# A change to a kernel

A Trainium2 kernel in raw Bass. Each change is traced through the code before it is run; then its result is given, and at the end why.

## The inputs

From the reference program:

~~~python
kernel_name = 'mk_flamingo_gated_d4_seqx_r8_5a9088'
~~~

The reference program's inputs, by name, type and shape:

~~~text
x: float32 [4, 512, 128]
ctx_1024: float32 [4, 77, 128]
mask_Bx1x1xS2_bk0: bool [4, 1, 1, 77]
mask_BxSxS2_bf0: bool [4, 512, 77]
g_xattn: float32 [4]
g_ffn: float32 [4]
L0_xattn_Wq: float32 [128, 128]
L0_xattn_bq: float32 [128]
L0_xattn_Wk: float32 [128, 128]
L0_xattn_bk: float32 [128]
L0_xattn_Wv: float32 [128, 128]
L0_xattn_bv: float32 [128]
L0_xattn_Wo: float32 [128, 128]
L0_xattn_bo: float32 [128]
L0_ffn_w1s: float32 [128, 512]
L0_ffn_w2s: float32 [128, 512]
L0_ffn_w3s: float32 [512, 128]
L0_ffn_W1: float32 [8, 128, 512]
L0_ffn_W2: float32 [8, 128, 512]
L0_ffn_W3: float32 [8, 512, 128]
L0_ffn_Wg: float32 [128, 8]
L1_xattn_Wq: float32 [128, 128]
L1_xattn_Wk: float32 [128, 128]
L1_xattn_Wv: float32 [128, 128]
L1_xattn_Wo: float32 [128, 128]
L1_xattn_rel_bias: float32 [16, 32]
L1_ffn_router_DE: float32 [128, 8]
L1_ffn_w1_eDF: float32 [8, 128, 352]
L1_ffn_w3_eDF: float32 [8, 128, 352]
L1_ffn_w2_eFD: float32 [8, 352, 128]
L1_ffn_ws1_DF: float32 [128, 352]
L1_ffn_ws3_DF: float32 [128, 352]
L1_ffn_ws2_FD: float32 [352, 128]
L2_xattn_wQ_w: float32 [1024, 128]
L2_xattn_wQ_b: float32 [1024]
L2_xattn_wK_w: float32 [1024, 128]
L2_xattn_wK_b: float32 [1024]
L2_xattn_wV_w: float32 [1024, 128]
L2_xattn_wV_b: float32 [1024]
L2_xattn_wOut_w: float32 [128, 1024]
L2_xattn_wOut_b: float32 [128]
L2_ffn_W_exp: float32 [128, 512]
L2_ffn_b_exp: float32 [512]
L2_ffn_up_weights: float32 [9, 256, 2, 2]
L2_ffn_up_bias: float32 [512]
L2_ffn_down_weights: float32 [9, 256, 2, 2]
L2_ffn_W_con: float32 [512, 128]
L2_ffn_b_con: float32 [128]
L2_ffn_down_bias: float32 [128]
L3_xattn_Wq: float32 [128, 128]
L3_xattn_Wkv: float32 [256, 128]
L3_xattn_Wout: float32 [128, 128]
L3_ffn_router_w: float32 [128, 16]
L3_ffn_gate_w: float32 [16, 128, 128]
L3_ffn_up_w: float32 [16, 128, 128]
L3_ffn_down_w: float32 [16, 128, 128]
~~~

## The kernel

This version passes the check below. Parts that the changes do not touch are left out, as marked.

~~~python
import numpy as np
import concourse.bass as bass
from concourse import mybir
from contextlib import ExitStack
P = 128
B, S, SK, D = 4, 512, 77, 128
TOKENS = B * S
TILES = TOKENS // P
QT = S // P
GROUPS = TILES // 4
BK = B * SK
HG = 8
UW = HG * SK
CHUNKS = tuple(min(c, UW - P) for c in range(0, UW, P))
# ... lines 15 to 19 left out
DELTAS = S + SK - 1
CHOICE_TILES = {0: TILES + 7, 1: TILES + 7, 3: TILES + 16}
# ... lines 22 to 28 stand in the diff
MASKED_L2 = -1e4
def relative_buckets():
    rp = np.arange(DELTAS) - (S - 1)
    half = BUCKETS // 2
    exact = half // 2
    dist = np.abs(rp)
    ratio = np.log(np.maximum(dist, 1).astype(np.float32) / np.float32(exact)).astype(np.float32)
    large = exact + (ratio / np.float32(np.log(128 / exact)) * np.float32(half - exact)).astype(np.int32)
    large = np.minimum(large, half - 1)
    return (rp > 0) * half + np.where(dist < exact, dist, large)
def shape_constants():
# ... lines 40 to 47 left out
    c["earlier"] = (np.arange(P)[:, None] < np.arange(P)[None, :]).astype(np.float32)
    c["bucket_hot"] = (np.arange(BUCKETS)[:, None] == relative_buckets()[None, ::-1]).astype(np.float32)
    j = np.arange(0, 16, 2, dtype=np.float32)
    inv = (np.float32(1.0) / np.power(np.float32(10000.0), j / np.float32(16))).astype(np.float32)
    freq = np.arange(S, dtype=np.float32)[None, :] * inv[:, None]
    cos, sin = np.cos(freq).astype(np.float32), np.sin(freq).astype(np.float32)
    c["rope_cos"] = np.tile(np.concatenate([cos, cos]), (8, 1))
    c["rope_sin"] = np.tile(np.concatenate([-sin, sin]), (8, 1))
# ... lines 56 to 69 stand in the diff
    f32, bf16, i32, u8 = mybir.dt.float32, mybir.dt.bfloat16, mybir.dt.int32, mybir.dt.uint8
    ALU, ACT, AX = mybir.AluOpType, mybir.ActivationFunctionType, mybir.AxisListType
    ds = bass.ds
    ctx = ExitStack()
    with ctx:
        ctx.enter_context(nc.allow_non_contiguous_dma(reason="small vectors and Toeplitz rows"))
        def sb(name, cols, dt=f32, parts=P):
            return ctx.enter_context(nc.sbuf_tensor(name, [parts, cols], dt))
# ... lines 78 to 81 left out
        region_a = sb("region_a", 9 * 1024 + 9 * 512)
# ... lines 83 to 88 left out
        earlier_less_1 = sb("earlier_less_1", P, bf16)
        ones_bf = sb("ones_bf", P, bf16)
# ... lines 91 to 143 left out
        NR = TILES * 16
# ... lines 145 to 153 stand in the diff
        expert_f = sb("expert_f", ROUTED_TILES[3])
        expert_of = sb("expert_of", ROUTED_TILES[0], i32)
        digits = sb("digits", ROUTED_TILES[3])
        up_fold = sb("up_fold", HID)
        down_fold = region_a[:, 9 * 1536 - HID:]
        zeros = y_out[0]
# ... lines 160 to 167 stand in the diff
            "phase_done", "keys_in", "values_in", "queries_in", "outs_in", "buckets_in", "loaded_rest", "zeros_set", "slots_zeroed", "kv_psum", "kT_ready",
            "rel_stored", "bias_first", "bias_loaded", "reloaded", "xn_ready", "xnT_psum", "xnT_sbuf", "qT_psum",
# ... lines 170 to 172 left out
            "logits_psum", "rank_psum", "hots_ready", "pos_ready", "weights_ready", "scattered", "scattered_second", "up_psum",
# ... lines 174 to 181 left out
        y_stored = [sem(f"y_stored{k}") for k in range(2)]
        def pairs(eng, n, body, first=1):
# ... lines 184 to 190 left out
        def exists(t, n):
            return 0 <= t < n if isinstance(t, int) else True
# ... lines 193 to 199 left out
        FFN = {0: dict(E=8, F=HID, act=ACT.Gelu), 1: dict(E=8, F=352, act=ACT.Silu),
# ... lines 201 to 212 left out
        for kind, l, part_ in phases:
# ... lines 214 to 216 left out
            barriers.append(before if joined else before + 1)
        UNIT = {0: 1, 1: 1, 3: 4}
        def group_range(kind, part, l):
            if kind == "dense":
                return range(GROUPS)
            first = GROUPS if l == 1 else GROUPS - 1
# ... lines 223 to 225 left out
        totals, at = {k: 0 for k in s}, []
# ... lines 227 to 284 left out
        scatters_before, n_scat = {}, 0
        for l in (0, 1, 3):
            scatters_before[l] = n_scat
            n_scat += TILES
        up_w = {0: region_a[:, 0:9 * 1024], 1: region_b[:, 0:9 * 704], 3: region_b[:, 0:16 * 256]}
        down_w = {0: region_a[:, 9 * 1024:9 * 1536], 1: region_b[:, 9 * 704:9 * 1088], 3: region_b[:, 4096:4096 + 16 * 128]}
        xnT_of = {0: region_c[:, 2880:2880 + TILES * P], 1: region_a[:, 3328:3328 + TILES * P],
                  2: region_a[:, 4096:4096 + TILES * P], 3: region_c[:, 0:TILES * P]}
        xn_of = {l: xn_all[:, :] for l in range(3)} | {3: keys[:, 2464:2464 + TILES * D]}
        LAG = {0: 4, 1: 4, 3: 4}
# ... lines 295 to 301 stand in the diff
        extra = {0: region_c[:, 0:2 * UW], 1: region_a[:, 6656:6656 + 2 * UW], 2: region_c[:, 0:2 * UW]}
        P_SLOTS = {l: [probs[0][:, :], probs[1][:, :], e[:, 0:UW], e[:, UW:2 * UW]] for l, e in extra.items()}
        P_SLOTS[3] = P_SLOTS[0][0:2]
        values = {0: region_b, 1: region_a[:, 9216:13312], 3: region_a}
        vw_keys = region_a[0:SK, 0:B * 16 * D]
# ... lines 307 to 320 left out
        def expert_loads(l, shared_names, names):
            F, E = FFN[l]["F"], FFN[l]["E"]
# ... lines 323 to 350 left out
        rest_loads += [
            (mask1_raw[:, :], d["mask1"].to_broadcast([P, BK])),
            (mask2[:, :].rearrange("p (t k) -> p t k", k=SK), d["mask2"].rearrange("(t p) k -> p t k", p=P)),
            (brow[0:1, D:2 * D], rows("L2_xattn_wOut_b")),
            (colk2[:, 0:8], d["L2_xattn_wQ_b"].rearrange("(c p) -> p c", p=P)),
# ... lines 356 to 364 stand in the diff
            1: [(ctxT[:, :], d["ctxT"])],
# ... lines 366 to 390 left out
        K_BANK = {0: 0, 1: 6, 3: 2}
# ... lines 392 to 403 stand in the diff
        down_T = region_a[:, 0:HID]
        down_result = keys[:, 4096:4096 + HID]
        block = ctx.enter_context(nc.Block())
        def experts_of(eng, l, t):
            E, U = FFN[l]["E"], UNIT[l]
            word = eng.value_load(expert_of[0:1, ds(t, 1)], min_val=0, max_val=E ** U - 1)
            return [(word // E ** i) % E if U > 1 else word for i in range(U)]
# ... lines 411 to 415 left out
        def _(sp):
# ... lines 417 to 425 left out
            for no, (kind, l, sub) in enumerate(phases):
                z = at[no]
                if kind == "keys" and l == 0:
# ... lines 429 to 431 left out
                    sp.dma_start(rel_dram.ap(), rel_by_delta).then_inc(s["rel_stored"], 16)
# ... lines 433 to 439 stand in the diff
                    if l == 0:
# ... lines 441 to 493 left out
                if kind == "routed":
                    U = UNIT[l]
# ... lines 496 to 505 stand in the diff
                            .then_inc(xin_loaded[k], 16)
                    def store(t, k):
                        sp.wait_ge(s["y_taken"], z["y_taken"] + t + 1)
                        sp.dma_start(sorted_rows(sorted_out[l], t), ffn_out[l][k][:, :].rearrange("p (a e) -> p a e", e=D))\
                            .then_inc(y_stored[k], 16)
                    for k in range(2):
                        load(0, k)
                    def body(i):
                        for k in range(2):
# ... lines 515 to 527 stand in the diff
                if kind == "combine":
                    for g in range(GROUPS):
# ... lines 530 to 546 left out
        def _(pe):
            mm, tr = nc.tensor.matmul, nc.tensor.transpose
            def keys_phase(l, z, before):
# ... lines 550 to 555 left out
                mm(bank(K_BANK[l], 0, BK), wk[:, :], ctxT[:, :], start=True, stop=True).then_inc(s["kv_psum"], 1)
# ... lines 557 to 568 left out
                if l == 0:
# ... lines 570 to 572 left out
                    mm(bank(1, 0, D), ones_row[0:1, :], brow[0:1, 0:D], start=False, stop=True).then_inc(s["rel_psum"], 1)
# ... lines 574 to 578 left out
                if l == 0:
                    pe.wait_ge(s["buckets_in"], 16 * len(bucket_loads))
                    mm(bank(6, 0, BANK, parts=16), rel_T[:, :], bucket_hot[:, 0:BANK], start=True, stop=True).then_inc(s["rel_psum"], 1)
                    mm(bank(7, 0, DELTAS - BANK, parts=16), rel_T[:, :], bucket_hot[:, BANK:DELTAS], start=True, stop=True)\
                        .then_inc(s["rel_psum"], 1)
            def last_keys():
                for n, w in enumerate((wk, wks)):
                    mm(bank(K_BANK[3] + n, 0, BK), w[:, :], ctxT[:, :], start=True, stop=True).then_inc(s["kv_psum"], 1)
# ... lines 587 to 595 left out
            def keys_phase2(z, before):
                pe.wait_ge(s["reloaded"], RELOADED_2)
                for j in range(16):
# ... lines 599 to 604 left out
                    mm(bank(j % 8, 0, BK), w[:, c * P:(c + 1) * P], ctxT[:, :], start=True, stop=True).then_inc(s["kv_psum"], 1)
# ... lines 606 to 640 left out
            def attention_phase(l, z, no):
                units = ATT[l]["units"]
                def normalised(t, k):
                    pe.wait_ge(s["xn_ready"], z["xn_ready"] + t + 1)
                    tr(bank(MIX, 0, D), xin[k][:, :], ident[:, :]).then_inc(s["xnT_psum"], 1)
# ... lines 646 to 727 left out
                def project(t):
                    pe.wait_ge(s["outT_sbuf"], z["outT_sbuf"] + t + 1)
                    o = bank(OUT, 384, 384 + D) if l == 3 else bank(MIX, 0, D)
                    if l == 3:
                        pe.wait_ge(s["out_scaled"], z["out_scaled"] + (t + 2 if exists(t + 1, TILES) else t + 1))
                        if 2 <= t < TILES - 2:
                            if t == 2:
# ... lines 735 to 742 stand in the diff
                        pe.wait_ge(s["x_new"], z["x_new"] + t + 1)
# ... lines 744 to 879 left out
            def router_phase(l, z):
# ... lines 881 to 885 left out
                for g in range(GROUPS):
# ... lines 887 to 893 left out
                        last = tr(bank(7 - g % 2, i * P, (i + 1) * P), xn_all[:, t * D:(t + 1) * D], ident[:, :])
# ... lines 895 to 904 stand in the diff
                pe.wait_ge(s["probs_ready"], z["probs_ready"])
# ... lines 906 to 921 left out
            def shared_steps(kind, part, l, z):
                F, E = FFN[l]["F"], FFN[l]["E"]
# ... lines 924 to 974 left out
            def routes_tail(l, z, up):
                W = TILES * 8
# ... lines 977 to 996 left out
            def routed_phase(l, z):
                F, U = FFN[l]["F"], UNIT[l]
# ... lines 999 to 1001 left out
                def normalised(t, k, first):
                    pe.wait_ge(xin_loaded[k], 16 * (z[f"xin_pairs{k}"] + (t - k) // 2 + 1) if isinstance(t, int)
# ... lines 1004 to 1008 left out
                    last.then_inc(s["xnT_psum"], 1)
# ... lines 1010 to 1031 left out
                pe.wait_ge(s["experts_ready"], EXPERTS_READY[l])
# ... lines 1033 to 1063 left out
        def _(act):
# ... lines 1065 to 1069 left out
            def repeat_context():
                run(repeated.rearrange("p (b h k) -> p b h k", b=B, k=SK),
                    ctxT[:, :].rearrange("p (b h k) -> p b h k", b=B, h=1).to_broadcast([P, B, HG, SK]), ACT.Copy).then_inc(s["repeated"], 1)
# ... lines 1073 to 1120 left out
            def attention_phase(l, z):
                units = ATT[l]["units"]
                def normalised(t, k):
                    act.wait_ge(s["xnT_psum"], z["xnT_psum"] + t + 1)
# ... lines 1125 to 1156 left out
                def layer_norm(t, k):
                    if t >= 2:
                        act.wait_ge(s["xnT_psum"], z["xnT_psum"] + t - 1)
# ... lines 1160 to 1239 left out
            def gate(l):
                act.wait_ge(s["hots_ready"], HOTS[l] + 1)
                run(r_m["kp"][:, :], r_m["m3"][:, :], ACT.Sigmoid).then_inc(s["gate_ready"], 1)
            def gate_rows(t):
# ... lines 1244 to 1246 left out
                run(rows_t, rows_t, ACT.Copy, scale=r_m["kp"][:, t:t + 1]).then_inc(s["gated"], 1)
            def router_phase(l, z, attention_z):
                if l == 3:
# ... lines 1250 to 1257 left out
                    run(r["prob"], r["prob"], ACT.Exp).then_inc(s["softmax_done"], 1)
                    return
                repeat_context()
                for g in range(GROUPS):
                    act.wait_ge(s["xnT_psum"], z["xnT_psum"] + g + 1)
# ... lines 1263 to 1299 left out
            def routed_phase(l, z):
                F, U = FFN[l]["F"], UNIT[l]
                n = ROUTED_TILES[l] // U
                x_T, y = ffn_inT[l], ffn_out[l]
                def normalised(t, k):
                    act.wait_ge(s["xnT_psum"], z["xnT_psum"] + t + 1)
# ... lines 1306 to 1311 left out
                def take_y(t, k, first_two):
                    act.wait_ge(s["y_psum"], z["y_psum"] + t + 1)
                    if not first_two:
                        act.wait_ge(y_stored[k], 16 * (z[f"y_pairs{k}"] + (t - k) // 2) if isinstance(t, int) else 16 * z[f"y_pairs{k}"] + (t - k) * 8)
# ... lines 1316 to 1345 left out
        def _(dve):
            tt, copy = nc.vector.tensor_tensor, nc.vector.tensor_copy
            links = [0]
            def link(instruction):
                links[0] += 1
                instruction.then_inc(s["dve_chain"], 1)
                dve.wait_ge(s["dve_chain"], links[0])
# ... lines 1353 to 1435 left out
            def keys_phase(l, z, before):
                if l == 2:
# ... lines 1438 to 1447 left out
                    copy(wq3[:, :, D - 1:D], colk2[:, 0:8].rearrange("p (c e) -> p c e", e=1)).then_inc(s["wq_ones"], 1)
                    for j in range(0, B * 4, 2):
# ... lines 1450 to 1452 left out
                        copy(vw_group(j), bank(j % 8, parts=SK).rearrange("p (i e) -> p i e", e=D)).then_inc(s["vw_taken_v"], 1)
# ... lines 1454 to 1465 left out
                if l == 0:
                    dve.wait_ge(s["keys_in"], 16 * len(key_loads))
                    tt(half_heads[:, :], heads8[:, 0:HG], heads8[:, HG:2 * HG], ALU.add).then_inc(s["half_heads_set"], 1)
                    dve.wait_ge(s["half_heads_set"], 1)
                    dve.wait_ge(s["outs_in"], 16 * len(out_loads))
                    copy(qT[0][:, :], cols[:, 2:3].to_broadcast([P, D])).then_inc(s["bv_ready"], 1)
# ... lines 1472 to 1493 left out
            def attention_phase(l, z):
                units = ATT[l]["units"]
                def normalised(t, k, first_two):
                    if not first_two:
                        dve.wait_ge(s["xnT_psum"], z["xnT_psum"] + t - 1)
# ... lines 1499 to 1502 left out
                def shift(t, h, p, first_ones):
# ... lines 1504 to 1528 left out
                    nc.vector.reduce_max(row_max[p][:, :].rearrange("p (a h) -> p a h", a=2), src, AX.X).then_inc(s["row_max_done"], 1)
                    dve.wait_ge(s["row_max_done"], z["row_max_done"] + u + 1)
                    tt(by_head(place), src, over_keys(row_max[p][:, :]), ALU.subtract).then_inc(s["scores_shifted"], 1)
                def top_of(t, h, p, first_ones):
# ... lines 1533 to 1536 left out
                    nc.vector.reduce_max(row_max[p][:, :].rearrange("p (a h) -> p a h", a=2), scores(p % 2), AX.X).then_inc(s["row_max_done"], 1)
# ... lines 1538 to 1545 left out
                def rotate(t, k):
# ... lines 1547 to 1551 left out
                    tt(qT[k][:, :], ropeA, ropeB, ALU.add).then_inc(s["qT_sbuf"], 1)
                def scale_out(t, k):
# ... lines 1554 to 1563 left out
                    tt(out_n[k][:, :].rearrange("p (h w) -> p h w", w=w - 1), o[:, :, 0:w - 1],
                       inv.to_broadcast([P, units * HG, w - 1]), ALU.mult).then_inc(s["out_scaled"], 1)
                def new_x(t, k):
                    dve.wait_ge(s["proj_psum"], z["proj_psum"] + t + 1)
                    y = bank(OUT, 384, 384 + D) if l == 3 else bank(OUT if l == 2 else MIX, 0, D)
                    if l == 0:
# ... lines 1570 to 1577 stand in the diff
                    normalise(t, xn_all[:, t * D + 1:(t + 1) * D], 1).then_inc(s["xn2_ready"], 1)
                if l == 2:
# ... lines 1580 to 1591 left out
                def body(i):
                    for k in range(2):
                        t = 2 * i + k
                        early = isinstance(t, int)
                        if l == 3:
# ... lines 1597 to 1602 left out
                            if exists(t - 1, TILES):
                                scale_out(t - 1, 1 - k)
# ... lines 1605 to 1621 stand in the diff
                            if exists(t + 1, TILES):
                                top_of(t + 1, 0, 2 - 2 * k, early and t == 0)
# ... lines 1624 to 1648 left out
                                second_norm(t - 3)
                for i in range(TILES // 2):
# ... lines 1651 to 1657 stand in the diff
                    second_norm(TILES - 3)
                scale_out(TILES - 1, 1)
                if l == 3:
# ... lines 1661 to 1667 stand in the diff
                    second_norm(TILES - 1)
            def router_phase(l, z):
                if l == 2:
                    return
# ... lines 1672 to 1678 stand in the diff
                choice_local(1)
                choice_bases(1)
                for c in range(2):
# ... lines 1682 to 1700 stand in the diff
                n = t1 - t0
                logit = half_of(r["logit"], h)[:, t0 * 16:t1 * 16]
                a, rev = r["a"][:, 0:n * 16], rc["rev"][:, 0:n * 16]
                top, best = half_tiles(r_m["m3" if c else "m1"], h)[:, t0:t1], r_m["m2"][:, 0:n]
                def over_n(ap):
                    return ap.rearrange("p (t e) -> p t e", e=1).to_broadcast([P, n, 16])
                if c:
                    first_hot = by_half_tile(hot_of(h, 0))[:, t0:t1, :]
                    link(nc.vector.scalar_tensor_tensor(by_te(logit), first_hot, -3e38, by_te(logit), ALU.mult, ALU.add))
                link(nc.vector.reduce_max(top, by_te(logit), AX.X))
                link(tt(by_te(a), by_te(logit), over_n(top), ALU.is_equal))
                link(tt(a, a, rev, ALU.mult))
                link(nc.vector.reduce_max(best, by_te(a), AX.X))
# ... lines 1714 to 1732 stand in the diff
                link(tt(over, both, rc["step"][:, :].rearrange("p (e t) -> p e t", t=TILES), ALU.is_gt))
                link(nc.vector.reduce_sum(r_m["nt"][:, :], over, AX.X))
# ... lines 1735 to 1763 stand in the diff
                link(nc.vector.reciprocal(r_m["sum"][:, :], r_m["sum"][:, :]))
# ... lines 1765 to 1776 stand in the diff
            def routes(l, z, gate_hid):
                E, W = 8, TILES * 8
                n = ROUTED_TILES[l]
                tile_major = r["a"][:, 0:W].rearrange("p (t e) -> p t e", e=E)
                hot, work = r["hot1"][:, 0:W], r["b"][:, 0:W]
# ... lines 1782 to 1798 left out
                nc.vector.tensor_tensor_scan(r_bf[1][:, 0:W], rc["carry"][:, 0:W], hot, 0.0, ALU.mult, ALU.add).then_inc(s["hots_ready"], 1)
# ... lines 1800 to 1808 left out
                link(nc.vector.reduce_sum(r_m["sr"][:, :], by_tile(work), AX.X))
                copy(pos[0][:, :], r_m["sr"][:, :]).then_inc(s["pos_ready"], 1)
                over = bank(7, 0, n * E).rearrange("p (n e) -> p n e", e=E)
# ... lines 1812 to 1815 left out
                copy(expert_of[:, 0:n], expert_f[:, 0:n]).then_inc(s["experts_ready"], 1)
# ... lines 1817 to 1858 left out
            def routed_phase(l, z):
# ... lines 1860 to 1865 left out
                def weights(t, k):
                    W = 2 * FFN[l]["F"]
# ... lines 1868 to 1872 left out
                dve.wait_ge(s["experts_ready"], EXPERTS_READY[l])
# ... lines 1874 to 1915 left out
        def _(pool):
# ... lines 1917 to 1919 left out
            def link(instruction):
                links[0] += 1
                instruction.then_inc(s["pool_chain"], 1)
                pool.wait_ge(s["pool_chain"], links[0])
            def load(dst, src):
                loads[0] += 1
                pool.dma_start(dst, src).then_inc(s["bfly_loaded"], 16)
                pool.wait_ge(s["bfly_loaded"], 16 * loads[0])
            def butterfly(src, dst_last, other, temps, weights, w_sb, rows_, stages, transposed):
                bufs = [src, other]
                def load_weights(n):
                    pool.dma_start(w_sb[n % 2], weights[stages[n], :, :, :].rearrange("(a k) i j -> a (k i j)", a=1)
                                   .to_broadcast([P, 4 * (HID // 2)])).then_inc(bfly_weights[n % 2], 16)
# ... lines 1933 to 1953 left out
            def up_butterfly():
                first, second, first_row = (region_b[:, 2880 + k * HID:2880 + (k + 1) * HID] for k in range(3))
# ... lines 1956 to 1960 left out
                def load_weights(n):
                    pool.dma_start(w_sb[n % 2], d["L2_ffn_up_weights"][n:n + 1, :, :, :].rearrange("a k i j -> a (k i j)")
                                   .to_broadcast([P, 4 * (HID // 2)])).then_inc(bfly_weights[n % 2], 16)
# ... lines 1964 to 1992 left out
            def gather(l, z):
                for k in range(2):
                    pool.wait_ge(y_stored[k], 16 * z[f"y_pairs{k}"])
                for t in range(TILES):
                    pool.indirect_dma_start(xn_all[:, t * D:(t + 1) * D], None, sorted_out[l][0],
                                            bass.IndirectOffsetOnAxis(ap=pos[0][:, t:t + 1], axis=0)).then_inc(gathered[t // 4], 16)
            def tile_rstd(t, k, z, streamed_z=None):
# ... lines 2000 to 2002 left out
                nc.gpsimd.tensor_scalar(tile_var[k][:, :], tile_mv[k][:, 1:2], EPS, None, ALU.add).then_inc(s["var_ready"], 1)
# ... lines 2004 to 2016 left out
            for no, (kind, l, sub) in enumerate(phases):
# ... lines 2018 to 2032 left out
                elif kind == "attention" and l == 0:
                    def bias_to_x(t):
                        pool.wait_ge(s["xn_ready"], z["xn_ready"] + t + 1)
                        tt(x[:, t * D:(t + 1) * D], x[:, t * D:(t + 1) * D], bias_x[:, :], ALU.add).then_inc(s["x_biased"], 1)
# ... lines 2037 to 2049 left out
                                fold_half(n // 2, n % 2)
                elif kind == "dense" or (kind == "attention" and l == 3):
# ... lines 2052 to 2058 stand in the diff
                        if t == 1:
                            layer_rstd(TILES - 4, TILES, z["mean_var_done"])
# ... lines 2061 to 2109 left out
                elif kind == "shared" and sub == 0:
                    pool.wait_ge(s["slots_zeroed"], 32)
                    for c in range(CHOICES[l]):
                        pool.wait_ge(s["pos_ready"], HOTS[l] + c + 1)
                        for t in range(TILES):
                            if l == 1:
                                pool.wait_ge(s["gated"], t + 1)
                            pool.indirect_dma_start(sorted_in[c], bass.IndirectOffsetOnAxis(ap=pos[c][:, t:t + 1], axis=0),
                                                    xn_of[l][:, t * D:(t + 1) * D], None).then_inc(s["scattered"], 16)
                elif kind == "routed" and l == 3:
                    pool.wait_ge(s["slots_zeroed"], 32)
                    in_attention = at[no - 2]
# ... lines 2122 to 2137 stand in the diff
                elif kind == "shared" and sub == 1:
                    if l == 0:
# ... lines 2140 to 2144 left out
def kernel(**inputs):
# ... lines 2146 to 2151 left out
    keep = {"g_xattn", "g_ffn"}
# ... lines 2153 to 2182 left out
~~~

## The check

Each version is built for the chip and then run in the instruction-level simulator with its race detector on. The run must end, and the outputs must be finite and agree with the reference within bounds. A version can fail by a data race, a semaphore race, a deadlock, NaN or inf, wrong values, a read of memory that it has not written, or a refusal by the build. The simulator fills memory that was never written with NaN and refuses most reads of bytes that still belong to an earlier tile.

## Change 1, to the kernel above

~~~diff
--- before.py
+++ after.py
@@ -22,7 +22,10 @@
 CHOICES = {0: 1, 1: 1, 3: 2}
 ROUTED_TILES = {l: CHOICES[l] * n for l, n in CHOICE_TILES.items()}
 CAPACITY = 320
-HALF = TILES // 2
+PARTS = (6, TILES - 6)
+PART_AT = (0, PARTS[0], TILES)
+PART_SLOTS = tuple(2 * n + 16 for n in PARTS)
+MAX_SLOTS = max(PART_SLOTS)
 STAGES = 9
 HID = 512
 BIG_ROW = -(2.0 ** 100)
@@ -56,14 +59,16 @@
     for e in (8, 16):
         c[f"rev{e}"] = np.broadcast_to(np.arange(e, 0, -1, dtype=np.float32), (P, TILES, e)).reshape(P, TILES * e)
         c[f"step{e}"] = np.broadcast_to(np.arange(TILES, dtype=np.float32) * P, (P, e, TILES)).reshape(P, e * TILES)
-        in_row = HALF if e == 16 else TILES
-        keep = np.ones((P, e, in_row), np.float32)
-        keep[:, :, 0] = 0
-        c[f"carry{e}"] = keep.reshape(P, e * in_row)
+        keeps = []
+        for in_row in (PARTS if e == 16 else (TILES,)):
+            keep = np.ones((P, e, in_row), np.float32)
+            keep[:, :, 0] = 0
+            keeps.append(keep.reshape(P, e * in_row))
+        c[f"carry{e}"] = np.concatenate(keeps, axis=1)
     c["digits"] = np.broadcast_to(np.tile(16.0 ** np.arange(4), ROUTED_TILES[3] // 4), (P, ROUTED_TILES[3]))
     n = ROUTED_TILES[0]
     c["slot8"] = np.broadcast_to(np.arange(n, dtype=np.float32)[None, :, None], (P, n, 8)).reshape(P, n * 8)
-    n = CHOICE_TILES[3]
+    n = MAX_SLOTS
     c["slot16"] = np.broadcast_to(np.arange(n, dtype=np.float32)[None, :, None], (P, n, 16)).reshape(P, n * 16)
     return {k: np.ascontiguousarray(v, dtype=np.float32) for k, v in c.items()}
 def flamingo_kernel(nc, d, out):
@@ -145,9 +150,9 @@
         region_r = sb("region_r", 10 * NR)
         r = {n: region_r[:, k * NR:(k + 1) * NR] for k, n in enumerate(
             ("logit", "a", "b", "hot1", "hot2", "tot1", "tot2", "scan1", "scan2", "prob"))}
-        r_bf = [sb(f"r_bf{k}", NR, bf16) for k in range(2)]
+        r_bf = [sb(f"r_bf{k}", 32 * PARTS[1], bf16) for k in range(2)]
         rc = {n: sb(f"rc_{n}", NR) for n in ("rev", "step", "carry")}
-        slot_no = sb("slot_no", CHOICE_TILES[3] * 16)
+        slot_no = sb("slot_no", MAX_SLOTS * 16)
         r_m = {n: sb(f"rm_{n}", 16) for n in ("m1", "m2", "m3", "nt", "cum", "base", "w1", "w2", "sum", "pf", "kp", "sr",
                                                 "sr1", "sr2", "cum0", "cum1", "first0", "first1", "both0", "both1", "later")}
         pos = [sb(f"pos{k}", TILES, i32) for k in range(2)]
@@ -160,8 +165,8 @@
         psum = ctx.enter_context(nc.psum_tensor("psum", [P, 8 * BANK], f32))
         def bank(n, a=0, b=BANK, parts=P):
             return psum[0:parts, n * BANK + a:n * BANK + b]
-        sorted_in = [nc.dram_tensor(f"sorted_in{c}", (CHOICE_TILES[3] * P, D), f32).ap() for c in range(2)]
-        sorted_out = {l: [nc.dram_tensor(f"sorted_out{l}_{c}", (n * P, D), f32).ap() for c in range(CHOICES[l])]
+        sorted_in = [nc.dram_tensor(f"sorted_in{c}", (MAX_SLOTS * P, D), f32).ap() for c in range(2)]
+        sorted_out = {l: [nc.dram_tensor(f"sorted_out{l}_{c}", ((PART_SLOTS[c] if l == 3 else n) * P, D), f32).ap() for c in range(CHOICES[l])]
                       for l, n in CHOICE_TILES.items()}
         rel_dram = nc.dram_tensor("rel_dram", (16, DELTAS), f32)
         s = {n: sem(n) for n in (
@@ -295,7 +300,7 @@
         hidT_of = {0: keys[:, 0:4096], 1: keys[:, 0:4096], 2: region_c[:, 0:4096]}
         up_now = {l: [(region_r if l < 3 else region_a[:, 7168:9216])[:, k * 1024:(k + 1) * 1024] for k in range(2)] for l in (0, 1, 3)}
         wide = [region_a[:, 4096 + k * 512:4096 + (k + 1) * 512] for k in range(6)]
-        slots_over = region_a[:, 9216:9216 + CHOICE_TILES[3] * 16]
+        slots_over = region_a[:, 9216:9216 + MAX_SLOTS * 16]
         ffn_in = {0: xin, 1: xin, 3: wide[0:2]}
         ffn_inT = {0: xnT, 1: xnT, 3: wide[2:4]}
         ffn_out = {0: y_out, 1: y_out, 3: wide[4:6]}
@@ -356,9 +361,9 @@
             (colk2[:, 8:16], d["L2_xattn_wK_b"].rearrange("(c p) -> p c", p=P)),
             (colk2[:, 16:24], d["L2_xattn_wV_b"].rearrange("(c p) -> p c", p=P))]
         def tables(E):
-            n = CHOICE_TILES[3 if E == 16 else 0]
+            n = MAX_SLOTS if E == 16 else CHOICE_TILES[0]
             t = [(rc[k][:, 0:TILES * E], d[f"{k}{E}"]) for k in ("rev", "step")] + [(slot_no[:, 0:n * E], d[f"slot{E}"])]
-            t.append((rc["carry"][:, 0:(HALF if E == 16 else TILES) * E], d[f"carry{E}"]))
+            t.append((rc["carry"][:, 0:TILES * E], d[f"carry{E}"]))
             return t + ([(digits[:, :], d["digits"])] if E == 16 else [])
         early_loads = {
             0: [(ctxT[:, :], d["ctxT_backwards"]), (wk[:, :], d["L1_xattn_WkT"]), (wv[:, :], d["L1_xattn_WvT"])],
@@ -392,12 +397,13 @@
         VJ = B
         KV = {0: dict(kv_psum=0), 1: dict(kv_psum=1 + VJ), 2: dict(kv_psum=2 * (1 + VJ)), 3: dict(kv_psum=2 * (1 + VJ) + 48)}
         HOTS = {0: 0, 1: 1, 3: 2}
-        RANKS = HALF * 16
+        RANKS = tuple(16 * n for n in PARTS)
+        FIRST_STEPS = PART_SLOTS[0] // UNIT[3]
         def ranks_at(h, c):
             at = (6, 152) if h == 0 else (1 + c, 0)
-            return bank(at[0], at[1], at[1] + RANKS)
+            return bank(at[0], at[1], at[1] + RANKS[h])
         def totals_at(h, c):
-            at = (6, 152 + RANKS + 16 * c) if h == 0 else (1 + c, RANKS)
+            at = (6, 152 + RANKS[0] + 16 * c) if h == 0 else (1 + c, RANKS[1])
             return bank(at[0], at[1], at[1] + 16)
         V_TAKEN = {0: 0, 1: VJ, 3: 2 * VJ}
         REPEATED = {0: 0, 1: 1, 3: 2}
@@ -433,7 +439,7 @@
                     sp.wait_ge(s["zeros_set"], 1)
                     for c in range(2):
                         sp.dma_start(sorted_in[c].rearrange("(t p) e -> p t e", p=P),
-                                     zeros[:, :].rearrange("p (a e) -> p a e", a=1).to_broadcast([P, CHOICE_TILES[3], D]))\
+                                     zeros[:, :].rearrange("p (a e) -> p a e", a=1).to_broadcast([P, MAX_SLOTS, D]))\
                             .then_inc(s["slots_zeroed"], 16)
                     continue
                 if kind == "attention":
@@ -496,10 +502,10 @@
                     n = ROUTED_TILES[l] // U
                     if l == 0:
                         sp.wait_ge(s["slots_zeroed"], 32)
-                    sp.wait_ge(s["scattered"], 16 * (scatters_before[l] + TILES))
+                    sp.wait_ge(s["scattered"], 16 * (scatters_before[l] + (2 * PARTS[0] if l == 3 else TILES)))
                     def sorted_rows(choices, t):
-                        second = len(choices) > 1 and not (isinstance(t, int) and t < n // 2)
-                        t = t - n // 2 if second else t
+                        second = len(choices) > 1 and not (isinstance(t, int) and t < FIRST_STEPS)
+                        t = t - FIRST_STEPS if second else t
                         return choices[int(second)][ds(t * (U * P), U * P), :].rearrange("(a p) e -> p a e", p=P)
                     def load(i, k):
                         sp.dma_start(ffn_in[l][k][:, :].rearrange("p (a e) -> p a e", e=D), sorted_rows(sorted_in[0:CHOICES[l]], 2 * i + k))\
@@ -515,13 +521,17 @@
                             t = 2 * i + k
                             if not exists(t, n):
                                 continue
-                            if exists(t + 2, n):
-                                if l == 3 and isinstance(i, int) and t + 2 == n // 2:
-                                    sp.wait_ge(s["scattered_second"], 16 * TILES)
+                            turn = l == 3 and isinstance(i, int)
+                            if exists(t + 2, n) and not (turn and t + 2 in (FIRST_STEPS, FIRST_STEPS + 1)):
                                 sp.wait_ge(s["xnT_psum"], z["xnT_psum"] + t + 1)
                                 load(i + 1, k)
                             if exists(t - 2, n):
                                 store(t - 2, k)
+                            if turn and t == FIRST_STEPS - 1:
+                                sp.wait_ge(s["scattered_second"], 32 * PARTS[1])
+                                for t2 in (FIRST_STEPS, FIRST_STEPS + 1):
+                                    sp.wait_ge(s["xnT_psum"], z["xnT_psum"] + t2 - 1)
+                                    load(t2 // 2, t2 % 2)
                     pairs(sp, n, body, n // 4 + 1 if l == 3 else 1)
                     for t in (n - 2, n - 1):
                         store(t, t % 2)
@@ -735,8 +745,8 @@
                                 pe.wait_ge(s["router_in"], ROUTER_IN[3])
                             pe.wait_ge(s["probsT_sbuf"], z["probsT_sbuf"] + t + 3)
                             mm(bank(OUT, 136, 152), xnT_of[3][:, (t - 2) * P:(t - 1) * P], router_w[:, :], start=True, stop=True)
-                        if t in (TILES - 5, TILES - 4):
-                            ranks(0, t - (TILES - 5))
+                        if t in (TILES - 7, TILES - 6):
+                            ranks(0, t - (TILES - 7))
                     mm(o, outT[:, :], wo[:, :], start=True, stop=True).then_inc(s["proj_psum"], 1)
                 def new_x_read(t):
                     if l != 2 and exists(t, TILES):
@@ -895,10 +905,10 @@
                     last.then_inc(s["xnT_psum"], 1)
             def ranks(h, c):
                 pe.wait_ge(s["hots_ready"], HOTS[3] + 2 * h + c + 1)
-                mm(ranks_at(h, c), earlier_less_1[:, :], r_bf[0][:, c * RANKS:(c + 1) * RANKS], start=True, stop=False)
-                mm(ranks_at(h, c), ones_bf[:, :], r_bf[1][:, c * RANKS:(c + 1) * RANKS], start=False, stop=True)
+                mm(ranks_at(h, c), earlier_less_1[:, :], r_bf[0][:, c * RANKS[h]:(c + 1) * RANKS[h]], start=True, stop=False)
+                mm(ranks_at(h, c), ones_bf[:, :], r_bf[1][:, c * RANKS[h]:(c + 1) * RANKS[h]], start=False, stop=True)
                 for first in range(c + 1):
-                    last = mm(totals_at(h, c), ones_bf[:, :], r_bf[1][:, first * RANKS + HALF - 1:(first + 1) * RANKS:HALF],
+                    last = mm(totals_at(h, c), ones_bf[:, :], r_bf[1][:, first * RANKS[h] + PARTS[h] - 1:(first + 1) * RANKS[h]:PARTS[h]],
                               start=first == 0, stop=first == c)
                 last.then_inc(s["rank_psum"], 1)
             def choices_tail(z):
@@ -1570,8 +1580,8 @@
                         dve.wait_ge(s["x_biased"], z["x_biased"] + t + 1)
                     if l == 3 and 2 <= t < TILES - 2:
                         copy(r["logit"][:, (t - 2) * 16:(t - 1) * 16], bank(OUT, 136, 152))
-                    if l == 3 and t in (TILES - 5, TILES - 4):
-                        choice_ranks(0, t - (TILES - 5))
+                    if l == 3 and t in (TILES - 7, TILES - 6):
+                        choice_ranks(0, t - (TILES - 7))
                     update_x(t, k, y, l, z)
                 def second_norm(t):
                     dve.wait_ge(s["rstd_ready"], z["rstd_ready"] + t + 1)
@@ -1605,17 +1615,19 @@
                             if exists(t + 3, TILES):
                                 normalised(t + 3, 1 - k, False)
                             if t in (TILES - 8, TILES - 7):
-                                choice_tops(0, t - (TILES - 8), 0, HALF // 2)
+                                choice_tops(0, t - (TILES - 8), 0, 4)
+                            if t == TILES - 6:
+                                choice_tops(0, 0, 4, PARTS[0])
+                            if t == TILES - 5:
+                                choice_counts(0, 0)
+                                choice_tops(0, 1, 4, PARTS[0])
                             if t == TILES - 4:
-                                choice_tops(0, 0, HALF // 2, HALF)
+                                choice_counts(0, 1)
                             if t == TILES - 3:
-                                choice_counts(0, 0)
-                                choice_tops(0, 1, HALF // 2, HALF)
-                            if t == TILES - 2:
-                                choice_counts(0, 1)
-                            if t == TILES - 1:
                                 choice_local(0)
                                 choice_bases(0)
+                            if t in (TILES - 2, TILES - 1):
+                                choice_places(0, t - (TILES - 2))
                         elif l == 0:
                             if exists(t - 2, TILES):
                                 new_x(t - 2, k)
@@ -1651,7 +1663,6 @@
                     body(i)
                 if l == 3:
                     new_x(TILES - 3, 1)
-                    choice_places(0, 0)
                 elif l != 2:
                     new_x(TILES - 2, 0)
                 if l == 2:
@@ -1661,7 +1672,6 @@
                     new_x(TILES - 2, 0)
                 new_x(TILES - 1, 1)
                 if l == 3:
-                    choice_places(0, 1)
                     choice_experts(0)
                 if l == 2:
                     second_norm(TILES - 2)
@@ -1672,7 +1682,7 @@
                 dve.wait_ge(s["logits_psum"], z["logits_psum"] + 1)
                 link(copy(r["logit"][:, (TILES - 4) * 16:TILES * 16], bank(0, 0, 4 * 16)))
                 for c in range(2):
-                    choice_tops(1, c, 0, HALF)
+                    choice_tops(1, c, 0, PARTS[1])
                     choice_counts(1, c)
                 for c in range(2):
                     choice_ranks(1, c)
@@ -1682,19 +1692,17 @@
                     choice_places(1, c)
                 choice_experts(1)
             def half_of(ap, h):
-                return ap[:, h * RANKS:(h + 1) * RANKS]
+                return ap[:, 16 * PART_AT[h]:16 * PART_AT[h + 1]]
             def half_tiles(ap, h):
-                return ap[:, h * HALF:(h + 1) * HALF]
+                return ap[:, PART_AT[h]:PART_AT[h + 1]]
             def by_te(ap):
                 return ap.rearrange("p (t e) -> p t e", e=16)
             def by_half_tile(ap):
-                return ap.rearrange("p (e t) -> p t e", t=HALF)
+                return ap.rearrange("p (e t) -> p t e", e=16)
             def by_half_expert(ap):
-                return ap.rearrange("p (e t) -> p e t", t=HALF)
-            def over_16(ap):
-                return ap.rearrange("p (t e) -> p t e", e=1).to_broadcast([P, HALF, 16])
-            def over_half(ap):
-                return ap.rearrange("p (e t) -> p e t", t=1).to_broadcast([P, 16, HALF])
+                return ap.rearrange("p (e t) -> p e t", e=16)
+            def over_half(ap, h):
+                return ap.rearrange("p (e t) -> p e t", t=1).to_broadcast([P, 16, PARTS[h]])
             def hot_of(h, c):
                 return half_of(r[f"hot{c + 1}"], h)
             def choice_tops(h, c, t0, t1):
@@ -1714,19 +1722,19 @@
                 link(tt(by_half_tile(hot_of(h, c))[:, t0:t1, :], by_te(a), over_n(best), ALU.is_equal))
                 if c == 0:
                     shifted = tt(by_te(half_of(r["prob"], h)[:, t0 * 16:t1 * 16]), by_te(logit), over_n(top), ALU.subtract)
-                    if h and t1 == HALF:
+                    if h and t1 == PARTS[1]:
                         shifted.then_inc(s["softmax_done"], 1)
             def choice_counts(h, c):
-                copy(r_bf[0][:, c * RANKS:(c + 1) * RANKS], hot_of(h, c))
-                nc.vector.tensor_tensor_scan(r_bf[1][:, c * RANKS:(c + 1) * RANKS], rc["carry"][:, 0:RANKS], hot_of(h, c), 0.0, ALU.mult, ALU.add)\
+                copy(r_bf[0][:, c * RANKS[h]:(c + 1) * RANKS[h]], hot_of(h, c))
+                nc.vector.tensor_tensor_scan(r_bf[1][:, c * RANKS[h]:(c + 1) * RANKS[h]], half_of(rc["carry"], h), hot_of(h, c), 0.0, ALU.mult, ALU.add)\
                     .then_inc(s["hots_ready"], 1)
             def choice_ranks(h, c):
                 dve.wait_ge(s["rank_psum"], HOTS[3] + 2 * h + c + 1)
-                tt(r[f"scan{c + 1}"][:, 0:RANKS], ranks_at(h, c), hot_of(h, c), ALU.mult)
+                tt(r[f"scan{c + 1}"][:, 0:RANKS[h]], ranks_at(h, c), hot_of(h, c), ALU.mult)
                 link(copy(r_m[f"both{h}" if c else f"first{h}"][:, :], totals_at(h, c)))
             def choice_local(h):
                 for c in range(2):
-                    link(nc.vector.reduce_sum(half_tiles(r_m[f"sr{c + 1}"], h), by_half_tile(r[f"scan{c + 1}"][:, 0:RANKS]), AX.X))
+                    link(nc.vector.reduce_sum(half_tiles(r_m[f"sr{c + 1}"], h), by_half_tile(r[f"scan{c + 1}"][:, 0:RANKS[h]]), AX.X))
             def choice_bases(h):
                 over = r["b"].rearrange("p (e t) -> p e t", t=TILES)
                 both = r_m[f"both{h}"][:, :].rearrange("p (e t) -> p e t", t=1).to_broadcast([P, 16, TILES])
@@ -1735,29 +1743,28 @@
                 link(nc.vector.tensor_tensor_scan(r_m[f"cum{h}"][:, :], ones16[:, :], r_m["nt"][:, :], 0.0, ALU.mult, ALU.add))
                 link(tt(r_m["base"][:, :], r_m[f"cum{h}"][:, :], r_m["nt"][:, :], ALU.subtract))
             def choice_places(h, c):
-                a, off, pf = r["a"][:, 0:RANKS], r_m["sr"][:, :], r_m["pf"][:, 0:HALF]
+                a, off, pf = r["a"][:, 0:RANKS[h]], r_m["sr"][:, :], r_m["pf"][:, 0:PARTS[h]]
                 if c:
                     link(nc.vector.scalar_tensor_tensor(off, r_m["base"][:, :], float(P), r_m[f"first{h}"][:, :], ALU.mult, ALU.add))
                 else:
                     link(nc.vector.tensor_scalar(off, r_m["base"][:, :], float(P), None, ALU.mult))
-                link(tt(by_half_expert(a), over_half(off), by_half_expert(hot_of(h, c)), ALU.mult))
+                link(tt(by_half_expert(a), over_half(off, h), by_half_expert(hot_of(h, c)), ALU.mult))
                 link(nc.vector.reduce_sum(pf, by_half_tile(a), AX.X))
                 link(tt(pf, pf, half_tiles(r_m[f"sr{c + 1}"], h), ALU.add))
                 copy(half_tiles(pos[c], h), pf).then_inc(s["pos_ready"], 1)
             def choice_experts(h):
-                n = CHOICE_TILES[3]
-                words = n // UNIT[3]
-                of_half, over = expert_f[:, h * n:(h + 1) * n], slots_over.rearrange("p (n e) -> p n e", e=16)
+                n = PART_SLOTS[h]
+                first, words = h * PART_SLOTS[0], n // UNIT[3]
+                first_word = first // UNIT[3]
+                of_half, over = expert_f[:, first:first + n], slots_over[:, 0:n * 16].rearrange("p (n e) -> p n e", e=16)
                 link(tt(over, r_m[f"cum{h}"][:, :].rearrange("p (n e) -> p n e", n=1).to_broadcast([P, n, 16]),
-                        slot_no[:, :].rearrange("p (n e) -> p n e", e=16), ALU.is_le))
+                        slot_no[:, 0:n * 16].rearrange("p (n e) -> p n e", e=16), ALU.is_le))
                 link(nc.vector.reduce_sum(of_half, over, AX.X))
                 link(nc.vector.tensor_scalar(of_half, of_half, 15.0, None, ALU.min))
-                link(tt(of_half, of_half, digits[:, h * n:(h + 1) * n], ALU.mult))
+                link(tt(of_half, of_half, digits[:, first:first + n], ALU.mult))
                 link(nc.vector.reduce_sum(r_m["kp"][:, 0:words], of_half.rearrange("p (n u) -> p n u", u=UNIT[3]), AX.X))
-                copy(expert_of[:, h * words:(h + 1) * words], r_m["kp"][:, 0:words]).then_inc(s["experts_ready"], 1)
+                copy(expert_of[:, first_word:first_word + words], r_m["kp"][:, 0:words]).then_inc(s["experts_ready"], 1)
             def choice_weights():
-                def tiles_of(ap, h_t_e):
-                    return ap.rearrange("p (h t e) -> p h t e" if h_t_e else "p (h e t) -> p h t e", h=2, e=16)
                 dve.wait_ge(s["softmax_done"], 2)
                 work = r["b"]
                 link(nc.vector.reduce_sum(r_m["sum"][:, :], by_te(r["prob"]), AX.X))
@@ -1765,12 +1772,13 @@
                 link(tt(r_m["both0"][:, :], r_m["both0"][:, :], r_m["first0"][:, :], ALU.subtract))
                 for c in range(2):
                     w, sr = r_m[f"w{c + 1}"], half_tiles(r_m[f"sr{c + 1}"], 1)
-                    a = r["a"][:, 0:RANKS]
-                    link(tt(by_half_expert(a), over_half(r_m["both0" if c else "first0"][:, :]), by_half_expert(hot_of(1, c)), ALU.mult))
-                    link(nc.vector.reduce_sum(r_m["later"][:, 0:HALF], by_half_tile(a), AX.X))
-                    link(tt(sr, sr, r_m["later"][:, 0:HALF], ALU.add))
+                    a = r["a"][:, 0:RANKS[1]]
+                    link(tt(by_half_expert(a), over_half(r_m["both0" if c else "first0"][:, :], 1), by_half_expert(hot_of(1, c)), ALU.mult))
+                    link(nc.vector.reduce_sum(r_m["later"][:, 0:PARTS[1]], by_half_tile(a), AX.X))
+                    link(tt(sr, sr, r_m["later"][:, 0:PARTS[1]], ALU.add))
                     link(nc.vector.tensor_scalar(r_m["kp"][:, :], r_m[f"sr{c + 1}"][:, :], float(CAPACITY), None, ALU.is_lt))
-                    link(tt(tiles_of(work, True), tiles_of(r["prob"], True), tiles_of(r[f"hot{c + 1}"], False), ALU.mult))
+                    for h in range(2):
+                        link(tt(by_te(half_of(work, h)), by_te(half_of(r["prob"], h)), by_half_tile(hot_of(h, c)), ALU.mult))
                     link(nc.vector.reduce_sum(w[:, :], by_te(work), AX.X))
                     link(tt(w[:, :], w[:, :], r_m["sum"][:, :], ALU.mult))
                     link(tt(w[:, :], w[:, :], r_m["kp"][:, :], ALU.mult))
@@ -2052,7 +2060,7 @@
                     def body(i):
                         for k in range(2):
                             tile_rstd(2 * i + k, k, z, z if l == 3 else None)
-                    for i in range(TILES // 2 - (l == 3)):
+                    for i in range(TILES // 2 - 2 * (l == 3)):
                         body(i)
                 elif kind == "attention" and l == 1:
                     for t in range(TILES):
@@ -2122,16 +2130,17 @@
                     for h in range(2):
                         for c in range(2):
                             pool.wait_ge(s["pos_ready"], HOTS[3] + 2 * h + c + 1)
-                            for t in range(h * HALF, (h + 1) * HALF):
-                                if (h, c, t) in ((0, 0, 2), (0, 0, 5)):
-                                    last_tile = TILES - 2 + (t == 5)
+                            for t in range(PART_AT[h], PART_AT[h + 1]):
+                                behind = ((0, 0, 2), (0, 0, 4), (0, 1, 0), (0, 1, 1))
+                                if (h, c, t) in behind:
+                                    last_tile = TILES - 4 + behind.index((h, c, t))
                                     tile_rstd(last_tile, last_tile % 2, in_attention, in_attention)
                                 pool.indirect_dma_start(sorted_in[h], bass.IndirectOffsetOnAxis(ap=pos[c][:, t:t + 1], axis=0),
                                                         xn_of[3][:, t * D:(t + 1) * D], None).then_inc(s["scattered_second" if h else "scattered"], 16)
                     for h in range(2):
                         for k in range(2):
-                            pool.wait_ge(y_stored[k], 16 * (z[f"y_pairs{k}"] + (h + 1) * CHOICE_TILES[3] // UNIT[3] // 2))
-                        for t in range(h * HALF, (h + 1) * HALF):
+                            pool.wait_ge(y_stored[k], 16 * (z[f"y_pairs{k}"] + ((TILES if h else FIRST_STEPS) + 1 - k) // 2))
+                        for t in range(PART_AT[h], PART_AT[h + 1]):
                             for c in range(2):
                                 pool.indirect_dma_start((keys if c else xn_all)[:, t * D:(t + 1) * D], None, sorted_out[3][h],
                                                         bass.IndirectOffsetOnAxis(ap=pos[c][:, t:t + 1], axis=0)).then_inc(gathered[t // 4], 16)
~~~

### Trace

1. The diff, in order.
 - Constants: `HALF` goes; `PARTS`=(6,10), `PART_AT`=(0,6,16), `PART_SLOTS`=(28,36), `MAX_SLOTS`=36.
 - Tables: `carry16` becomes 96+160 columns, `slot16` 576.
 - SBUF: `r_bf` 320 bf16 columns, `slot_no` 576. DRAM: `sorted_in` 36 tiles, `sorted_out[3]` 28 and 36.
 - `slots_over`: region_a 9216:9792. `tables(E)` loads follow.
 - `RANKS`=(96,160), `FIRST_STEPS`=7; PSUM places in bank 6 and banks 1, 2.
 - SP: zeroing width, `scattered` count, `sorted_rows`, the load turn.
 - PE: `ranks(0,c)` at t=9,10; slices by `RANKS[h]`.
 - DVE: `choice_*` moved earlier and resized; `choice_weights` split by part.
 - Pool: attention loop loses two more tiles; `behind` runs four; scatter and gather ranges and `y_stored` counts.

2. Sizes. TILES=16, so the old half had 2·8+16=32 slots. Part 0 places 12 tiles of rows over 16 experts and needs at most 12+16=28; part 1 needs 36. 28+36=64=`ROUTED_TILES[3]`. With UNIT 4 that is 7 and 9 steps, 16 in all. `expert_f` is cut 0:28 and 28:64, `expert_of` 0:7 and 7:16. Since 28 is a multiple of 4, the digits stay in phase. `r_m["kp"]` holds 9 words of 16. These fit.

3. Tables. `half_of(rc["carry"],0)` is 0:96 with a zero every 6, and part 1 is 96:256 with a zero every 10, matching the (e t) layouts. For E=8 the carry is 128=TILES·8. `rev` repeats per tile, so a prefix is valid. `slot_no` needs 576 for E=16 and 184 for E=8. The SBUF growth is 256+256 bytes per partition; the total cannot be formed.

4. PSUM. `ranks_at(0,c)` is bank 6, 152:248; totals are 248:264 and 264:280, below the projection at 384. Part 1 takes 0:160 and 160:176 of banks 1 and 2. The totals slice for h=0 is 5:96:6 and for h=1 is 9:160:10, 16 columns each. `r_bf` reaches 192 or 320 columns. All are inside one 2 KiB bank.

5. Do the logits exist when the tops read them? `new_x(t)` copies logit tile t-2. After the loop DVE runs `new_x(TILES - 3, 1)`, so body t runs `new_x(t-3)` and has tile t-5. At t=8, tile 3 is there for 0:4; at t=10, tile 5 for 4:6. The old t=12 had tile 7 for 4:8, the same margin. Whether `new_x` stands ahead of the tops inside a body is in left-out lines. Part 1 starts after `new_x(13)` gave tile 11 and the bank 0 copy gave 12..15.

6. Can the earlier ranks deadlock? Counts(0,0) are in body 11 and PE needs them in project(9), which DVE awaits in `new_x(9)`, body 12. Counts(0,1) are in body 12, project(10) needs them, and `new_x(10)` is in body 13. One new neighbour appears: in body 12 `normalised(15)` now precedes the counts. It waits for `xnT_psum` z+14, the transpose of tile 13. Project(10) itself waits for `out_scaled` 12, from scale_out(11) in body 12; the transpose of tile 13 feeds the scores soon needed there, so it should precede project(10) on PE. The exact PE loop order is left out; the printed waits show no cycle.

7. Does ranks(0,1) overwrite the shared bank 6 columns before DVE reads ranks(0,0)? Project(10) waits for `out_scaled` 12, in body 12, where `new_x(9)` also falls. The old pair was project(12) with body 14 and `new_x(11)`, the identical shift. `new_x_read` also makes PE wait for `x_new`, which `update_x` gives after `choice_ranks`. The Trainium skill asks for guarding by bank and quadrant; the `out_scaled` wait guards the whole bank.

8. Local, bases, places. Choice_ranks(0,1) is in body 13, where `choice_local(0)` follows it. Places run in bodies 14 and 15 from `base`, `first0`, `sr1`, `sr2`. No printed line between writes those. Part 1 overwrites `scan`, `a`, `pf` only from the router on, with links between dependent operations.

9. Pool order, the candidate for a cycle. The loop now covers tiles 0..11. Pool then waits for pos_ready(0,0), body 14, before rstd(12). Could body 14 need rstd(12)? Tile 12's new x comes only in body 15, so no. Logits of tile 11, the last streamed, need rstd(11), inside the loop. Rstd(12) and rstd(13) follow without awaiting c=1; rstd(13) needs `new_x(13)`, after the loop. Rstd(14) awaits pos_ready(0,1), body 15, which precedes `new_x(13)`. Nothing goes round. Pool runs 12,13,14,15 in order, so `rstd` counts keep their meaning.

10. Scatter and SP. `scattered` rises by 16·12 in part 0, and SP waits for scatters_before+12. `scattered_second` rises 2·10·16=320=32·10. At t=5 and 6 the loads of 7 and 8 are skipped; after store(4) at t=6 SP waits 320, then `xnT_psum` z+6 and z+7, and calls load(3,1) and load(4,0), which are steps 7 and 8. At t=7 it loads 9. Each step is loaded once, each slot after its reader. Store(5) still comes at t=7, as take_y(7) needs. Static trips run through i=4 (t=9); symbolic t≥10 stores t-2≥8, in part 1.

11. Gather. h=0 waits for 4 stores on k=0 (steps 0,2,4,6) and 3 on k=1. Can store(8) fill the count early? `take_y` for step 8 waits for 16·4 on that semaphore, so it is issued later. h=1 waits for 8 and 8, where TILES equals the 16 steps. Tiles 6,7 of group 1 now arrive in the second round, and `gathered[1]` reaches the same total.

12. Experts, weights, scratch. PE and DVE wait once for `EXPERTS_READY[l]`; the value is left out. Weight products are per part with matching (e t) views, and the rank addition covers `sr` 6:16. `slots_over` grows by columns 9728:9792; `up_now[3]` ends at 9216 and `down_fold` starts at 13312, while the extent of `values[3]` is left out.

13. The counts, shapes and orders agree throughout. The riskiest new access is the earlier ranks(0,1) write into bank 6, closed by the `out_scaled` and `x_new` waits; next come Pool's waits ahead of rstd(12..15), closed by the placement of places in bodies 14 and 15. The forecast is a pass, with leftover risk in the unprinted loop order and region_a columns.

Verdict before the run: it passes the check (chance of passing: 80 in 100).

### Result

The version passed the check.

## Why change 1 passed

A near version deadlocked:

~~~text
DeadlockException: Deadlock detected!
simulate(): machine quiescent with 7 timeline(s) still parked — deadlock:
  Core 0: ACT waits for PE, PE waits for SP, SP waits for ACT.
  The program has branches, so an instruction said to be still to come may never run.
  Core 0: ACT is stuck at I-6785 (Activation, kernel.py:1318): xnT_psum (Sem116) is 121 and must be >= 122. PE I-4734 (Matmult, kernel.py:1020) adds 1 on each pass of its loop, and PE is stuck in that loop at I-4823; 1 more instruction would add to it.
[cut]
~~~

From that version to this one:

~~~diff
--- before.py
+++ after.py
@@ -526,9 +526,7 @@
                                 sp.wait_ge(s["xnT_psum"], z["xnT_psum"] + t + 1)
                                 load(i + 1, k)
-                            if exists(t - 2, n) and not (turn and FIRST_STEPS <= t < FIRST_STEPS + 2):
+                            if exists(t - 2, n):
                                 store(t - 2, k)
                             if turn and t == FIRST_STEPS - 1:
-                                for late in (FIRST_STEPS - 2, FIRST_STEPS - 1):
-                                    store(late, late % 2)
                                 sp.wait_ge(s["scattered_second"], 32 * PARTS[1])
                                 for t2 in (FIRST_STEPS, FIRST_STEPS + 1):
~~~

The tightest place is the turn between the two parts in SP's routed loop. At t=5 and t=6 SP now skips the usual loads of steps 7 and 8; at t=6 it waits for `scattered_second`, then loads both. Any store placed before those loads must need only outputs that the engines can finish from steps 0 to 6.

The near version put `store(late, late % 2)` for steps 5 and 6 there. `store(6)` waits for `y_taken` z+7, and ACT takes y. The message shows ACT parked at `xnT_psum` 121, needing 122, PE waiting for SP, and SP waiting for ACT. Likely PE sat at the `xin_loaded` wait for step 7, whose load SP had placed behind the late stores. Which late store blocked is not named.

Here, at t=6, only `store(4)` stands ahead of the turn. `store(5)` comes at t=7 and `store(6)` at t=8, after `load(t2 // 2, t2 % 2)` has issued steps 7 and 8. The stores still meet `take_y`: step 7 needs 48 above the phase's starting count on `y_stored[1]`, from steps 1, 3 and 5. The rule, from code and message, is that a store may not precede the load its output pipeline still needs. PE's and ACT's loop order is left out, so that `store(4)` needs no later load rests on the run.

On a chip. No chip run of this version is shown, and a pass in the simulator leaves that open.

The trace in hindsight. Step 10 came nearest: it recounted the waits, loads and the place of `store(5)`. It did not ask whether `store(4)`, now ahead of the loads of steps 7 and 8, could wait on one of them, which is the risk the near version met.

Step 6 is false in "One new neighbour appears": `choice_counts(0, 0)` in body 11 also follows a `normalised`, that of tile 14, waiting for `xnT_psum` z+13.

The pass settles, in build and simulation, the doubts on PE's order in step 6, the `region_a` columns and `EXPERTS_READY` in step 12, and the SBUF total in step 3. Steps 4 and 7 took `OUT` to be bank 6, whose value is left out; step 5 also rested on left-out body order.

To carry over. When loads in a software-pipelined routed loop are held back for a second scatter, check for each store issued before them that its `y_taken` count can be reached from the steps already loaded.
